# A change to a kernel

A Trainium2 kernel in raw Bass. Each change is traced through the code before it is run; then its result is given, and at the end why.

## The kernel

This version passes the check below. Parts that the changes do not touch are left out, as marked.

~~~python
from contextlib import ExitStack
import concourse.bass as bass
from concourse import mybir
F32 = mybir.dt.float32
F32R = mybir.dt.float32r
I32 = mybir.dt.int32
ALU = mybir.AluOpType
ACT = mybir.ActivationFunctionType
AX = mybir.AxisListType
P = 128
B, S, D = 8, 512, 256
H, HD = 16, 16
DH = 1024
QT = S // P
DT = D // P
HT = DH // P
QUAD = 4
NQUAD = H // QUAD
SPLIT = 4 * HD
ROWS = SPLIT + 2
VW = HD + 1
VX = 288
EPS = 1e-5
PIECE = 1024
BEHIND = 2
STAGES = 6
SCALE = 1.0 / float(S) ** 0.5
RSQRT_SEED = float(0x5F3759DF)
TINY = 1e-30
NEWTON = 3
STEPS = NQUAD * QT
RING = 4
LAG = 2
X_AT = 5
MAXES = H * QT // 2
SAFE_SQUARES = 1e34
PAIRS = 2 * H
UNITS = H
X2_CUT = 3 * P
KB = 1024
def build_program(nc, x, xT, wqT, wkT, wvT, bqk, bv, gamma, beta, w1T, w2T, h1T, h2T, scales,
                  w3T, s3, ident, out):
    base = (nc.sbuf_base + 63) // 64 * 64
    top = [base]
    def place(name, shape, dt, at=None):
        size = 4
        for n in shape[1:]:
            size *= n
        where = top[0] if at is None else at
        if at is None:
            top[0] += (size + 31) // 32 * 32
        return nc.alloc_sbuf_tensor_at(name, shape, dt, offset=where)
    def both(name, shape, at=None):
        rounded = place(name, shape, F32R, at)
        return rounded, rounded[:].bitcast(F32)
    W1 = place("w1", [P, DT, DH], F32R)
# ... lines 57 to 60 left out
    WQ = place("wq", [P, DT, D], F32)
    WK = place("wk", [P, DT, D], F32)
    WV = place("wv", [P, DT, D], F32)
    A = top[0]
    hidA_hi, hidA_hif = both("hidA_hi", [P, HT, S])
    hidA_full = place("hidA_full", [P, HT, S], F32, top[0])
    hidA_lo, hidA_lof = both("hidA_lo", [P, HT, S])
    Z = place("z", [P, QT, D], F32, A)
    XB = place("x_plus_beta", [P, QT, D], F32, A + 4 * KB)
    PM = place("diag_probs", [P, 2, QUAD, P], F32, A + 24 * KB)
    QKlo, QKlo_f = both("qk_lo", [P, 2 * DT, S], A + 8 * KB)
    QKf = place("qk_full", [P, 2 * DT, S], F32, A + 16 * KB)
    QKhi, QKhi_f = both("qk_hi", [P, 2 * DT, S], A + 24 * KB)
    C = top[0]
    hidC_hi, hidC_hif = both("hidC_hi", [P, HT, S])
    hidC_full = place("hidC_full", [P, HT, S], F32, top[0])
    hidC_lo, hidC_lof = both("hidC_lo", [P, HT, S])
    X2hi, X2hif = both("x2T_hi", [P, DT, S], C)
    X2lo, X2lof = both("x2T_lo", [P, DT, S], C + 4 * KB)
    SIL = place("gate", [P, 2, S], F32, C + 8 * KB)
    PT = place("probsT", [P, RING, QUAD, S], F32, C)
    SQ = place("qk_squares", [P, 2 * DT, S], F32, C + 24 * KB)
    RAW = [place(f"raw_weights{n}", [P, PIECE], F32, at) for n, at in enumerate(
        (C, C + 4 * KB, C + 8 * KB, C + 12 * KB, A, A + 4 * KB))]
    ABS = place("raw_weights_lost", [P, 2, PIECE], F32, C + 16 * KB)
    XT = place("xT_sb", [P, DT, S], F32)
    ZB = place("z_blocks", [P, HD, 2 * HD], F32)
    ST, ST_f = both("stacks", [P, 2, QUAD, 2, S])
    VXT = place("v_ones", [P, QT, VX], F32)
    X = place("x_tok", [P, QT, D], F32)
    Vm = place("v_negative", [P, QT, D], F32, top[0])
    T1 = place("scaled_y", [P, QT, D], F32, top[0])
    OUT = place("out_tok", [P, QT, D], F32)
    GAM = place("gamma_b", [P, D], F32)
    BET = place("beta_b", [P, D], F32)
    BV = place("bv_b", [P, D], F32)
    S3 = place("s3_b", [P, D], F32)
    ID = place("ident_sb", [P, P], F32)
    MASK = place("mask", [P, P], F32)
    ONE = place("ones_col", [P, 32], F32)
    WB = place("w_chunk", [P, 2, S], F32)
    BQK = place("bqk", [P, 2 * DT], F32)
    SC = place("scales", [P, 4, HT], F32)
    NEGM = place("neg_max", [P, 2, P], F32)
    MROW, MROW_f = both("max_rows", [MAXES, 2, 2, P])
    QSUM = place("qk_square_sums", [P, 2 * DT], F32)
    QSUM1 = place("qk_square_sum", [P, 1], F32)
    TABLE = place("table_loads", [P, 2], F32)
    GRANT = place("guard_skipped", [P, STEPS + 1], F32)
    REC = place("rec", [P, HD], F32)
    STAT = place("stats", [P, QT, 6], F32)
    MV = place("mean_var", [P, QT, 2], F32)
    NV = place("neg_half_var", [P, QT], F32)
    NY = place("rstd", [P, QT], F32)
    NY_i = NY[:].bitcast(I32)
    NT = place("newton_tmp", [P, QT], F32)
    LOST = place("lost", [P, 32], F32)
    LOST1 = place("lost_row", [P, 1], F32)
    ONESF = place("ones_f", [P, 1], F32)
    FLAG = place("inexact", [1, 1], I32)
    UNBOUNDED = place("scores_unbounded", [1, 1], I32)
    assert top[0] <= nc.sbuf_usable_end, top[0] - nc.sbuf_usable_end
    qk_rows = nc.dram_tensor("qk_rows", [4, D, 2, S], F32, kind="Internal").ap()
    max_rows = nc.dram_tensor("max_rows_d", [2, H * QT * P], F32, kind="Internal").ap()
    with ExitStack() as ctx:
        PS = ctx.enter_context(nc.psum_tensor("PS", [P, 8, 512], F32))
        def sem(name):
            return ctx.enter_context(nc.semaphore(name))
        consts_in, qk_w_in, v_w_in, bqk_in = sem("consts_in"), sem("qk_w_in"), sem("v_w_in"), sem("bqk_in")
        piece_in = [sem(f"piece_in{n}") for n in range(STAGES)]
        xT_in, x_in = sem("xT_in"), sem("x_in")
        stack_in = [sem("stack_in0"), sem("stack_in1")]
        chunk_in = [sem("chunk_in0"), sem("chunk_in1")]
        rows_stored, max_stored, out_stored = sem("rows_stored"), sem("max_stored"), sem("out_stored")
        consts_set, masks_set = sem("consts_set"), sem("masks_set")
        w_rounded, lost, lost_summed = sem("w_rounded"), sem("lost"), sem("lost_summed")
        lost_row_summed, lost_all_summed = sem("lost_row_summed"), sem("lost_all_summed")
        flag_set = sem("flag_set")
        qk_proj, v_proj = sem("qk_proj"), sem("v_proj")
        qk_biased = sem("qk_biased")
        qk_split = sem("qk_split")
        squared, squares_summed = sem("squared"), sem("squares_summed")
        range_known = sem("range_known")
        v_taken, v_step, v_ready = sem("v_taken"), sem("v_step"), sem("v_ready")
        scored = sem("scored")
        maxed = sem("maxed")
        max_turned = sem("max_turned")
        max_hi_done, max_split = sem("max_hi_done"), sem("max_split")
# ... lines 149 to 165 left out
        def per_batch(body):
            for b in range(B):
                body(b, b == 0, b == B - 1)
        def after(engine, s, b, n, count):
            value = n * b + count
            if value > 0:
                engine.wait_ge(s, value)
        LOADS_S, LOADS_T = 32, 32
        IN_PER_BATCH = 2 * LOADS_S + 2 * LOADS_T
        def after_stack(engine, b, group, transposed):
            had = (2 * LOADS_S + (group // 2) * LOADS_T + LOADS_T) if transposed else (group // 2 + 1) * LOADS_S
            after(engine, stack_in[group % 2], b, IN_PER_BATCH, had)
        def step(layer, m, k):
            return ((layer - 2) * HT + m) * HT + k
        UNIT_AT = {2 + 7 * u + 2 * (u // (UNITS // 2)): u for u in range(UNITS)}
        TURN_AT = {58: 0, 116: 1}
        def bank1(m, which):
            return 4 + (2 * m + 2 + which) % 4
        def bank23(m):
            return 4 + (m + 2) % 4
        def bank_qk(n):
            return (6, 7, 0, 1)[n]
        START_BANKS = (0, 4)
        CHUNKS = 2 * HT + 2 * 2 * HT + QT * 4
        def x2_part(part):
            if part == 0:
                return PS[:, 4:4 + DT, 0:X2_CUT], slice(0, X2_CUT)
            return PS[:, 6, 0:DT * P].rearrange("p (c s) -> p c s", c=DT), slice(X2_CUT, S)
        PIECES = [(src, w, k, PIECE // w.shape[2])
                  for src, w in ((w1T, W1), (w2T, W2), (h1T, G1), (h2T, G2), (w3T, W3))
                  for k in range(0, w.shape[1], PIECE // w.shape[2])]
        N_CONSTS = 6
        @block.sync
        def _(sp):
# ... lines 200 to 207 left out
            def load_stacks(b, group, transposed):
                n, back = 2 * H, 2 * QUAD * (group - 1)
                if group >= 2:
                    if transposed:
                        after(sp, scoredT, b, n, back)
                    else:
                        after(sp, scored, b, UNITS, back // 2)
                elif transposed:
                    after(sp, scored, b, UNITS, back // 2 + UNITS)
                else:
                    after(sp, scoredT, b, n, back)
                if group == 0 and not transposed:
                    after(sp, rows_stored, b, 8 * 16, 8 * 16)
                rows = qk_rows.rearrange("r (d h) a s -> (r d) h a s", d=HD)
                if not transposed:
                    for side in range(2):
                        heads = group * QUAD + 2 * side
                        sp.dma_start(ST_f[side * SPLIT:(side + 1) * SPLIT, group % 2, :, 0, :],
                                     rows[:, heads:heads + 2, :, :].rearrange("p h a s -> p (h a) s")).then_inc(
                                         stack_in[group % 2], 16)
                else:
                    sp.dma_start(ST_f[0:SPLIT, group % 2, :, :, :],
                                 rows[:, group * QUAD:(group + 1) * QUAD, :, :]).then_inc(stack_in[group % 2], 16)
                    if group % 2 == 0:
                        after(sp, max_stored, b, 32, 16 * (group // 2 + 1))
                    sp.dma_start(ST_f[SPLIT:ROWS, group % 2, :, 0, :],
                                 max_rows[:, group * QUAD * S:(group + 1) * QUAD * S].rearrange(
                                     "r (h s) -> r h s", h=QUAD)).then_inc(stack_in[group % 2], 16)
            def store_rows(b):
                for part, done, products in ((QKhi_f, qk_biased, ((0, 1), (0, 2))), (QKlo_f, qk_split, ((2, 3), (1, 3)))):
                    for a in range(2):
                        after(sp, done, b, 2 * DT, (a + 1) * DT)
                        for r in products[a]:
                            sp.dma_start(qk_rows[r, :, a, :].rearrange("(t p) s -> p t s", p=P),
                                         part[:, a * DT:(a + 1) * DT, :]).then_inc(rows_stored, 16)
            def chunks(b, first, count, source):
                for c in range(first, first + count):
                    after(sp, chunk_used, b, CHUNKS, c - 1)
                    src, shape = source(c - first)
                    sp.dma_start(WB[:, c % 2, 0:shape[0] * shape[1]].rearrange("p (k m) -> p k m", m=shape[1]),
                                 src).then_inc(chunk_in[c % 2], 16)
            def store_max(b, half):
                after(sp, max_split, b, 2, half + 1)
                sp.dma_start(max_rows[:, half * MAXES * P:(half + 1) * MAXES * P].rearrange("r (q p) -> q r p", p=P),
                             MROW_f[:, half, :, :]).then_inc(max_stored, 16)
            def start_attention(b):
                store_max(b, 0)
                load_stacks(b, 0, True)
                store_max(b, 1)
            def feed_forward(b, last, general):
                def hidden(src, m):
                    return lambda c: (src.rearrange("(k p) m -> p k m", p=P)[:, 4 * c:4 * c + 4, m * P:(m + 1) * P], (4, P))
                def head_group(g):
                    if not last:
                        load_stacks(b + 1, g, False)
# ... lines 263 to 287 left out
                    c0 += 4
            store_rows(0)
            for g in range(NQUAD):
                load_stacks(0, g, False)
            start_attention(0)
            def attention(b, first, last):
                if not last:
                    after(sp, v_proj, b, QT, QT)
                    sp.dma_start(XT[:], xT[(b + 1) * D:(b + 2) * D, :].rearrange("(t p) s -> p t s", p=P)).then_inc(xT_in, 16)
                load_stacks(b, 1, True)
                load_stacks(b, 2, True)
                after(sp, out_ready, b, QT, 0)
                sp.dma_start(X[:], x[b * S:(b + 1) * S, :].rearrange("(t p) d -> p t d", p=P)).then_inc(x_in, 16)
                if not first:
                    sp.dma_start(out[(b - 1) * S:b * S, :].rearrange("(t p) d -> p t d", p=P), OUT[:]).then_inc(out_stored, 16)
                load_stacks(b, 3, True)
                if not last:
                    store_rows(b + 1)
            def from_first_feed_forward(general):
                def body(b, first, last):
                    if not first:
                        attention(b, first, last)
                    feed_forward(b, last, general)
                per_batch(body)
            attention(0, True, False)
            sp.wait_ge(flag_set, 1)
            inexact = sp.value_load(FLAG[0:1, 0:1], min_val=0, max_val=1)
            with sp.If(inexact):
                from_first_feed_forward(True)
            with sp.Else():
                from_first_feed_forward(False)
# ... lines 319 to 322 left out
            sp.wait_ge(max_stored, 2 * 16 * B)
        @block.gpsimd
        def _(pool):
            nc.gpsimd.memset(MASK[:], 1.0).then_inc(masks_set, 1)
            nc.gpsimd.memset(ONE[:], 0.0).then_inc(masks_set, 1)
            pool.wait_ge(masks_set, 2)
            nc.gpsimd.affine_select(out=MASK[:], in_=MASK[:], compare_op=ALU.is_ge, fill=0.0, base=0,
                                    pattern=[[-1, P]], channel_multiplier=1).then_inc(masks_set, 1)
            nc.gpsimd.memset(ONE[:, HD:HD + 1], 1.0).then_inc(masks_set, 1)
            def low_part(n_before, b, full, hi, lo, m):
                after(pool, hi_done, b, 3 * HT, n_before + m + 1)
                nc.gpsimd.tensor_tensor(lo[:, m, :], full[:, m, :], hi[:, m, :], ALU.subtract).then_inc(lo_done, 1)
            def masks(b, s):
                kt = s % QT
                if s == 0:
                    after(pool, y_done, b, QT, 0)
                after(pool, probs_ready, b, 2 * STEPS, 2 * s + 2)
                after(pool, pv_done, b, STEPS, s - 1)
                nc.gpsimd.tensor_tensor(PM[:, s % 2, :, :], PT[:, s % RING, :, kt * P:(kt + 1) * P],
                                        MASK[:].rearrange("p (a m) -> p a m", a=1).to_broadcast([P, QUAD, P]),
                                        ALU.mult).then_inc(diag_ready, 1)
            def split_qk(b):
                for n in range(2 * DT):
                    after(pool, qk_biased, b, 2 * DT, n + 1)
                    nc.gpsimd.tensor_tensor(QKlo[:, n, :], QKf[:, n, :], QKhi_f[:, n, :],
                                            ALU.subtract).then_inc(qk_split, 1)
            def body(b, first, last):
                for s in range(STEPS):
                    masks(b, s)
                    if s == X_AT:
                        after(pool, x_in, b, 16, 16)
                        nc.gpsimd.tensor_tensor(XB[:], X[:], BET[:].rearrange("p (a d) -> p a d", a=1).to_broadcast(
                            [P, QT, D]), ALU.add).then_inc(beta_added, 1)
                if not last:
                    split_qk(b + 1)
                for m in range(HT):
                    low_part(0, b, hidA_full, hidA_hif, hidA_lo, m)
                for m in range(HT):
                    low_part(HT, b, hidC_full, hidC_hif, hidC_lo, m)
                for m in range(HT):
                    low_part(2 * HT, b, hidA_full, hidA_hif, hidA_lo, m)
            split_qk(0)
            for n in range(len(PIECES)):
                _, w, k, kts = PIECES[n]
                raw = RAW[n % STAGES][:].rearrange("p (k m) -> p k m", k=kts)
                pool.wait_ge(w_rounded, n + 1)
                nc.gpsimd.tensor_tensor(raw, raw, w[:, k:k + kts, :].bitcast(F32), ALU.subtract).then_inc(lost, 1)
            pool.wait_ge(consts_in, 16 * N_CONSTS)
            per_batch(body)
        @block.scalar
        def _(act):
            def take_x2_hi(b, part):
                after(act, x2_turned, b, 2, part + 1)
                src, dst = x2_part(part)
                nc.scalar.activation(X2hi[:, :, dst], src, ACT.Identity).then_inc(x2_hi_done, 1)
            def bias_qk(b, parts):
                for n in parts:
                    after(act, qk_proj, b, 2 * DT, n + 1)
                    nc.scalar.activation(QKf[:, n, :], PS[:, bank_qk(n), :], ACT.Identity,
                                         bias=BQK[:, n:n + 1])
                    nc.scalar.activation(QKhi[:, n, :], PS[:, bank_qk(n), :], ACT.Identity,
                                         bias=BQK[:, n:n + 1]).then_inc(qk_biased, 1)
            def square_qk(b, n):
                after(act, qk_biased, b, 2 * DT, n + 1)
                nc.scalar.activation(SQ[:, n, :], QKhi_f[:, n, :], ACT.Square,
                                     accum_out=QSUM[:, n:n + 1]).then_inc(squared, 1)
            def load_piece(n):
                src, w, k, kts = PIECES[n]
                act.dma_start(RAW[n % STAGES][:].rearrange("p (k m) -> p k m", k=kts),
                              src.rearrange("(k p) m -> p k m", p=P)[:, k:k + kts, :]).then_inc(piece_in[n % STAGES], 16)
            def round_piece(n):
                _, w, k, kts = PIECES[n]
                act.wait_ge(piece_in[n % STAGES], 16 * (n // STAGES + 1))
                nc.scalar.activation(w[:, k:k + kts, :], RAW[n % STAGES][:].rearrange("p (k m) -> p k m", k=kts),
                                     ACT.Identity).then_inc(w_rounded, 1)
            def sum_lost(n):
                act.wait_ge(lost, n + 1)
                if n >= 2:
                    act.wait_ge(lost_summed, n - 1)
                nc.scalar.activation(ABS[:, n % 2, :], RAW[n % STAGES][:], ACT.Abs,
                                     accum_out=LOST[:, n:n + 1]).then_inc(lost_summed, 1)
            def body(b, first, last):
                for s in range(STEPS):
                    for pair in range(2):
                        after(act, scoredT, b, 2 * STEPS, 2 * s + pair + 1)
                        if s >= RING:
                            after(act, pv_done, b, STEPS, s - RING + 1)
                        nc.scalar.activation(PT[:, s % RING, 2 * pair:2 * pair + 2, :],
                                             PS[:, 2 * pair:2 * pair + 2, :], ACT.Exp,
                                             scale=SCALE).then_inc(exp_done, 1)
                if not last:
                    bias_qk(b + 1, range(DT))
                take_x2_hi(b, 0)
                if not last:
                    bias_qk(b + 1, range(DT, 2 * DT))
                take_x2_hi(b, 1)
                nc.scalar.activation(TABLE[:, 0:1], ONESF[:], ACT.Silu)
                for m in range(HT):
                    after(act, ffn1, b, 2 * HT, 2 * m + 1)
                    if m >= 2:
                        after(act, up_done, b, HT, m - 1)
                    nc.scalar.activation(SIL[:, m % 2, :], PS[:, bank1(m, 0), :], ACT.Silu,
                                         scale=SC[:, 0, m:m + 1]).then_inc(gate_done, 1)
                    if m < 2 * DT and not last:
                        square_qk(b + 1, m)
                for layer, full in ((2, hidC_full), (3, hidA_full)):
                    for m in range(HT):
                        after(act, ffn23, b, 2 * HT, (layer - 2) * HT + m + 1)
                        nc.scalar.activation(full[:, m, :], PS[:, bank23(m), :], ACT.Gelu,
                                             scale=SC[:, layer, m:m + 1]).then_inc(gelu_done, 1)
                if not last:
                    nc.scalar.activation(TABLE[:, 1:2], ONESF[:], ACT.Exp)
            act.wait_ge(consts_set, 1)
            nc.scalar.activation(TABLE[:, 0:1], ONESF[:], ACT.Identity)
            act.dma_start(WQ[:], wqT.rearrange("(t p) m -> p t m", p=P)).then_inc(qk_w_in, 16)
            act.dma_start(BQK[:], bqk).then_inc(bqk_in, 16)
            for n in range(STAGES):
                load_piece(n)
            act.wait_ge(bqk_in, 16)
            bias_qk(0, range(2 * DT))
            for n in range(2 * DT):
                square_qk(0, n)
            act.wait_ge(consts_in, 16 * N_CONSTS)
            for n in range(len(PIECES) + BEHIND):
                if n < len(PIECES):
                    round_piece(n)
                if n >= BEHIND:
                    sum_lost(n - BEHIND)
                if 0 <= n - BEHIND < len(PIECES) - STAGES:
                    act.wait_ge(lost_summed, n - BEHIND + 1)
                    load_piece(n - BEHIND + STAGES)
            act.wait_ge(lost_summed, len(PIECES))
            per_batch(body)
        @block.vector
        def _(dve):
            nc.vector.memset(ONESF[:], 1.0).then_inc(consts_set, 1)
            nc.vector.memset(ST_f[SPLIT:ROWS, :, :, 1, :], 1.0).then_inc(consts_set, 1)
            nc.vector.memset(VXT[:], 1.0).then_inc(consts_set, 1)
            nc.vector.memset(NEGM[:], 0.0).then_inc(consts_set, 1)
            def take_v(b):
                after(dve, v_proj, b, QT, QT)
                after(dve, pv_done, b, STEPS, 0)
                nc.vector.tensor_tensor(
                    v_part(slice(0, QT)),
                    PS[:, 2:4, :].rearrange("p a (t h e) -> p (a t) h e", t=2, e=HD),
                    BV[:].rearrange("p (a h e) -> p a h e", a=1, e=HD).to_broadcast([P, QT, H, HD]),
                    ALU.add).then_inc(v_taken, 1)
            def v_part(t):
                return VXT[:, t, 0:H * VW].rearrange("p t (h e) -> p t h e", e=VW)[:, :, :, 0:HD]
            def guard_v(b, t):
                after(dve, v_taken, b, 1, 1)
                if t == 0:
                    after(dve, out_stored, b, 16, -16)
                v, negative = v_part(slice(t, t + 1)), Vm[:, t:t + 1, :].rearrange("p t (h e) -> p t h e", e=HD)
                nc.vector.tensor_scalar(negative, v, 0.0, None, ALU.min).then_inc(v_step, 1)
                after(dve, v_step, b, QT, t + 1)
                nc.vector.scalar_tensor_tensor(out=v, in0=v, scalar=0.0, in1=negative,
                                               op0=ALU.max, op1=ALU.add).then_inc(v_ready, 1)
            def row_max(b, unit, bank=0):
                i, half = divmod(unit, 2)
                after(dve, scored, b, UNITS, unit + 1)
                for side in range(2):
                    h = i // 2 * QUAD + i % 2 + 2 * side
                    at = h % (H // 2) * QT + 2 * half
                    nc.vector.tensor_reduce(NEGM[:, h // (H // 2), at:at + 2],
                                            PS[:, bank + 2 * side:bank + 2 * side + 2, :], AX.X, ALU.max,
                                            negate=True).then_inc(maxed, 1)
            def sum_squares(b):
                after(dve, squared, b, 2 * DT, 2 * DT)
                nc.vector.tensor_reduce(QSUM1[:], QSUM[:], AX.X, ALU.add).then_inc(squares_summed, 1)
            def split_max(b, half):
                after(dve, max_turned, b, 2, half + 1)
                after(dve, max_stored, b, 32, 0)
                nc.vector.tensor_copy(MROW[:, half, 0, :], PS[0:MAXES, 0, 0:P]).then_inc(max_hi_done, 1)
                if half == 0:
                    nc.vector.tensor_scalar(UNBOUNDED[:], PS[0:1, 0, P:P + 1], SAFE_SQUARES, 0.0,
                                            ALU.is_le, ALU.is_equal).then_inc(range_known, 1)
                after(dve, max_hi_done, b, 2, half + 1)
                nc.vector.tensor_tensor(MROW[:, half, 1, :], PS[0:MAXES, 0, 0:P], MROW_f[:, half, 0, :],
                                        ALU.subtract).then_inc(max_split, 1)
            def guard(b, s, bounded):
                if bounded:
                    after(dve, exp_done, b, 2 * STEPS, 2 * s + 2)
                    nc.vector.memset(GRANT[:, s:s + 1], 0.0).then_inc(probs_ready, 2)
                    return
                for pair in range(2):
                    after(dve, exp_done, b, 2 * STEPS, 2 * s + pair + 1)
                    p = PT[:, s % RING, 2 * pair:2 * pair + 2, :]
                    nc.vector.tensor_scalar(p, p, 0.0, None, ALU.max).then_inc(probs_ready, 1)
            def take_z(b, g):
                after(dve, pv_done, b, STEPS, QT * (g + 1))
                nc.vector.transpose(ZB[:], PS[:, 4 + g % 2, :].rearrange("p (r c) -> p c r", c=HD)).then_inc(zT_taken, 1)
                after(dve, zT_taken, b, NQUAD, g + 1)
                nc.vector.tensor_scalar(REC[:].rearrange("p (c e) -> p c e", e=1), ZB[:, :, HD:HD + 1], TINY, None,
                                        ALU.max).then_inc(rec_done, 1)
                after(dve, rec_done, b, 2 * NQUAD, 2 * g + 1)
                nc.vector.reciprocal(REC[:], REC[:]).then_inc(rec_done, 1)
                after(dve, rec_done, b, 2 * NQUAD, 2 * g + 2)
                nc.vector.tensor_tensor(
                    Z[:, g, :].rearrange("p (c e) -> p c e", e=HD), ZB[:, :, 0:HD],
                    REC[:].rearrange("p (c e) -> p c e", e=1).to_broadcast([P, HD, HD]), ALU.mult).then_inc(z_taken, 1)
            def rstd(tiles, step, b, n, count, meanwhile=None):
                done = [count]
                y, nv, t = NY[:, tiles], NV[:, tiles], NT[:, tiles]
                one = tiles.stop - tiles.start == 1
                def then(ins, wait=True):
                    done[0] += 1
                    ins.then_inc(step, 1)
                    if wait:
                        after(dve, step, b, n, done[0])
                then(nc.vector.tensor_scalar(y, MV[:, tiles, 1], EPS, None, ALU.add))
                then(nc.vector.tensor_scalar(nv, y, -0.5, None, ALU.mult), False)
                then(nc.vector.tensor_scalar(NY_i[:, tiles], NY_i[:, tiles], -0.5, RSQRT_SEED, ALU.mult, ALU.add), False)
                if meanwhile is not None:
                    then(meanwhile(), False)
                after(dve, step, b, n, done[0])
                for _ in range(NEWTON):
# ... lines 540 to 545 left out
                    then(nc.vector.scalar_tensor_tensor(out=y, in0=t, scalar=1.5, in1=y,
                                                        op0=ALU.add, op1=ALU.mult))
                return done[0]
            def normalize(src, dst, t):
                return nc.vector.tensor_scalar(dst[:, t, :], src[:, t, :], MV[:, t, 0:1], NY[:, t:t + 1],
                                               ALU.subtract, ALU.mult)
            RS1, RS = 3 + 2 * NEWTON, 3 + 3 * NEWTON
            N_NORM = 2 + RS1
            N_TILE = 2 * N_NORM + 3
            N12 = QT * N_TILE
            def norm_steps(b, count):
                n = [count]
                def then(ins, wait=True):
                    n[0] += 1
                    ins.then_inc(norm_step, 1)
                    if wait:
                        after(dve, norm_step, b, N12, n[0])
                return n, then
            def statistics(src, t, b, n, then, meanwhile=None):
                then(nc.vector.bn_stats(STAT[:, t, :], src[:, t, :]))
                nc.vector.memset(NT[:, t:t + 1], 0.0)
                then(nc.vector.bn_aggr(MV[:, t, :], STAT[:, t, :]))
                n[0] = rstd(slice(t, t + 1), norm_step, b, N12, n[0], meanwhile)
            def first_norm(b, t):
                n, then = norm_steps(b, t * N_TILE)
                after(dve, z_taken, b, NQUAD, t + 1)
                if t == 0:
                    after(dve, x_in, b, 16, 16)
                then(nc.vector.tensor_tensor(Z[:, t, :], Z[:, t, :], X[:, t, :], ALU.add))
                statistics(Z, t, b, n, then, lambda: nc.vector.scalar_tensor_tensor(
                    out=Z[:, t, :], in0=Z[:, t, :], scalar=MV[:, t, 0:1], in1=GAM[:], op0=ALU.subtract, op1=ALU.mult))
                if t == 0:
                    after(dve, beta_added, b, 1, 1)
                then(nc.vector.scalar_tensor_tensor(out=X[:, t, :], in0=Z[:, t, :], scalar=NY[:, t:t + 1],
                                                    in1=XB[:, t, :], op0=ALU.mult, op1=ALU.add), False)
                assert n[0] == t * N_TILE + N_TILE - N_NORM
            def second_norm(b, t):
                n, then = norm_steps(b, t * N_TILE + N_TILE - N_NORM)
                after(dve, norm_step, b, N12, n[0])
                statistics(X, t, b, n, then)
                assert n[0] == (t + 1) * N_TILE
                normalize(X, X, t).then_inc(x2_ready, 1)
            def split_x2(b):
                for part in range(2):
                    after(dve, x2_hi_done, b, 2, part + 1)
                    src, dst = x2_part(part)
                    nc.vector.tensor_tensor(X2lo[:, :, dst], src, X2hif[:, :, dst], ALU.subtract).then_inc(x2_split, 1)
            N_LAST = 3 * QT + RS
            def add_y(b, tiles, back=0):
                for t in tiles:
                    if t == 0:
                        after(dve, x2_ready, b, QT, QT)
                        after(dve, out_stored, b, 16, 0)
                    after(dve, y_done, b, QT, t + 1 - QT * back)
                    nc.vector.tensor_tensor(T1[:, t, :], PS[:, bank23(t), 0:D], S3[:], ALU.mult).then_inc(y_taken, 1)
                    after(dve, y_taken, b, QT, t + 1 - QT * back)
                    nc.vector.tensor_tensor(X[:, t, :], X[:, t, :], T1[:, t, :], ALU.add).then_inc(last_step, 1)
                    after(dve, last_step, b, N_LAST, 2 * t + 1 - N_LAST * back)
                    nc.vector.bn_stats(STAT[:, t, :], X[:, t, :]).then_inc(last_step, 1)
# ... lines 605 to 617 left out
            def attention(b, first, bounded):
                for s in range(STEPS):
                    guard(b, s, bounded)
                    if LAG - 1 <= s < LAG + 2 and not first:
                        last_norm(b, (s - LAG + 1,))
                    g, ago = divmod(s - (QT - 1 + LAG), QT)
                    if ago == 0 and g >= 0:
                        take_z(b, g)
                    if ago == 1 and g >= 0:
                        first_norm(b, g)
                    if ago == 2 and g >= 0:
                        second_norm(b, g)
                for g in range(NQUAD):
                    last_ago = STEPS - 1 - (QT - 1 + LAG) - QT * g
                    if last_ago < 0:
                        take_z(b, g)
                    if last_ago < 1:
                        first_norm(b, g)
                    if last_ago < 2:
                        second_norm(b, g)
            def body(b, first, last):
                after(dve, range_known, b, 1, 1)
                nc.vector.memset(GRANT[:, STEPS:], 0.0)
                unbounded = dve.value_load(UNBOUNDED[0:1, 0:1], min_val=0, max_val=1)
                with dve.If(unbounded):
                    attention(b, first, False)
                with dve.Else():
                    attention(b, first, True)
                split_x2(b)
                if not last:
                    take_v(b + 1)
                for m in range(HT):
                    after(dve, gate_done, b, HT, m + 1)
                    after(dve, ffn1, b, 2 * HT, 2 * m + 2)
                    if m == 0 and not last:
                        after(dve, qk_split, b, 2 * DT, 4 * DT)
                    if m == 4 and not last:
                        sum_squares(b + 1)
                        after(dve, rows_stored, b, 8 * 16, 16 * 16)
                    nc.vector.scalar_tensor_tensor(out=hidA_full[:, m, :], in0=PS[:, bank1(m, 1), :],
                                                   scalar=SC[:, 1, m:m + 1], in1=SIL[:, m % 2, :],
                                                   op0=ALU.mult, op1=ALU.mult).then_inc(up_done, 1)
                    after(dve, up_done, b, HT, m + 1)
                    nc.vector.tensor_copy(hidA_hi[:, m, :], hidA_full[:, m, :]).then_inc(hi_done, 1)
                for layer, full, hi in ((2, hidC_full, hidC_hi), (3, hidA_full, hidA_hi)):
                    for m in range(HT):
                        if not last:
                            for n in range(step(layer, m, 0), step(layer, m, HT)):
                                if n in TURN_AT:
                                    split_max(b + 1, TURN_AT[n])
                                if n in UNIT_AT:
                                    row_max(b + 1, UNIT_AT[n])
                        after(dve, gelu_done, b, 2 * HT, (layer - 2) * HT + m + 1)
                        nc.vector.tensor_copy(hi[:, m, :], full[:, m, :]).then_inc(hi_done, 1)
                        if not last and layer == 2 and m < QT:
                            guard_v(b + 1, m)
                add_y(b, range(QT - 1))
                if last:
                    last_norm(B)
            dve.wait_ge(consts_in, 16 * N_CONSTS)
            dve.wait_ge(consts_set, 4)
            take_v(0)
            for t in range(QT):
                guard_v(0, t)
            sum_squares(0)
            for half in range(2):
                for unit in range(half * UNITS // 2, (half + 1) * UNITS // 2):
                    row_max(0, unit, START_BANKS[unit % 2])
                split_max(0, half)
            dve.wait_ge(lost_summed, len(PIECES))
            nc.vector.tensor_reduce(LOST1[:], LOST[:, 0:len(PIECES)], AX.X, ALU.add).then_inc(lost_row_summed, 1)
            dve.wait_ge(lost_all_summed, 1)
            nc.vector.tensor_scalar(FLAG[:], PS[0:1, 7, 0:1], 0.0, None, ALU.not_equal).then_inc(flag_set, 1)
            per_batch(body)
        @block.tensor
        def _(pe):
            def project(b, parts):
                after(pe, xT_in, b, 16, 16)
                for n in parts:
                    if n == 0:
                        after(pe, y_taken, b, QT, -QT)
                    if n == DT:
                        after(pe, exp_done, b, 2 * STEPS, 0)
                    w, c = (WQ, WK)[n // DT], n % DT
                    for k in range(DT):
                        ins = nc.tensor.matmul(PS[:, bank_qk(n), :], w[:, k, c * P:(c + 1) * P], XT[:, k, :],
                                               start=(k == 0), stop=(k == DT - 1))
                    ins.then_inc(qk_proj, 1)
            def project_v(b, tiles):
                if b == 0:
                    pe.wait_ge(v_w_in, 16)
                for t in tiles:
                    for k in range(DT):
                        ins = nc.tensor.matmul(PS[:, 2 + t // 2, t % 2 * D:(t % 2 + 1) * D],
                                               XT[:, k, t * P:(t + 1) * P], WV[:, k, :],
                                               start=(k == 0), stop=(k == DT - 1))
                    ins.then_inc(v_proj, 1)
            def row_scores(b, unit, behind_turn=False, banks=(0,)):
# ... lines 716 to 719 left out
                if unit == 0:
                    after(pe, qk_biased, b, 2 * DT, 2 * DT)
                    after(pe, v_taken, b, 1, 1)
                elif unit >= len(banks):
                    after(pe, maxed, b, PAIRS, 2 * (unit - len(banks) + 1))
                if behind_turn:
                    after(pe, max_split, b, 2, 1)
                for n, qt in enumerate((2 * half, 2 * half + 1)):
                    for side in range(2):
                        rows = slice(side * SPLIT, (side + 1) * SPLIT)
                        ins = nc.tensor.matmul(PS[:, banks[unit % len(banks)] + 2 * side + n, :],
                                               ST[rows, group % 2, slot, 0, qt * P:(qt + 1) * P],
                                               ST[rows, group % 2, slot + 1, 0, :],
                                               start=True, stop=True)
                ins.then_inc(scored, 1)
            def keep_warm(bank, products):
                for _ in range(products):
                    nc.tensor.matmul(PS[:, bank, :], W1[:, 0, 0:P], W1[:, 0, 0:512], start=True, stop=True)
            def turn_max(b, half, pairs):
                after(pe, maxed, b, PAIRS, pairs)
                if half == 0:
                    after(pe, squares_summed, b, 1, 1)
                    nc.tensor.matmul(PS[0:1, 0, P:P + 1], QSUM1[:], ONESF[:], start=True, stop=True)
                nc.tensor.transpose(PS[:, 0, 0:P], NEGM[:, half, :], ID[:]).then_inc(max_turned, 1)
            def scores_T(b, s):
                g, kt = divmod(s, QT)
                if kt == 0:
                    after_stack(pe, b, g, True)
                for pair in range(2):
                    if s:
                        after(pe, exp_done, b, 2 * STEPS, 2 * s + pair - 1)
                    else:
                        after(pe, max_split, b, 2, 2)
                        after(pe, maxed, b, PAIRS, PAIRS)
                    for j in (2 * pair, 2 * pair + 1):
                        ins = nc.tensor.matmul(PS[:, j, :], ST[0:ROWS, g % 2, j, 1, kt * P:(kt + 1) * P],
                                               ST[0:ROWS, g % 2, j, 0, :], start=True, stop=True)
                    ins.then_inc(scoredT, 1)
            def values(b, s):
                g, kt = divmod(s, QT)
                bank = 4 + g % 2
                if kt == 0:
                    if g < 2:
                        after(pe, y_taken, b, QT, g - 1)
                    else:
                        after(pe, zT_taken, b, NQUAD, g - 1)
                after(pe, probs_ready, b, 2 * STEPS, 2 * s + 2)
                after(pe, v_ready, b, QT, QT)
                lo, hi = kt * P, (kt + 1) * P
                for j in range(QUAD):
                    nc.tensor.matmul(PS[32 * j:32 * j + 32, bank, lo:S], ONE[:, 0:32],
                                     PT[:, s % RING, j, lo:S], start=(kt == 0), stop=False,
                                     skip_group_check=True)
                if kt:
                    for j in range(QUAD):
                        h = g * QUAD + j
                        nc.tensor.matmul(PS[32 * j:32 * j + 32, bank, 0:lo], VXT[:, kt, VW * h:VW * h + 32],
                                         PT[:, s % RING, j, 0:lo], start=False, stop=False,
                                         skip_group_check=True)
                after(pe, diag_ready, b, STEPS, s + 1)
                for j in range(QUAD):
                    h = g * QUAD + j
                    ins = nc.tensor.matmul(PS[32 * j:32 * j + HD, bank, lo:hi], VXT[:, kt, VW * h:VW * h + HD],
                                           PM[:, s % 2, j, :], start=False, stop=(kt == QT - 1),
                                           skip_group_check=True)
                ins.then_inc(pv_done, 1)
# ... lines 786 to 797 left out
            def feed_forward(b, last, general):
                chunk = [0]
                def beside(n):
                    if last:
                        return
                    if n in TURN_AT:
                        turn_max(b + 1, TURN_AT[n], (TURN_AT[n] + 1) * H)
                    if n in UNIT_AT:
                        row_scores(b + 1, UNIT_AT[n], behind_turn=UNIT_AT[n] == UNITS // 2)
                def product(out, kts, weights, data, when, signal, per_chunk, swapped=False, meanwhile=None):
                    for k in range(kts):
                        if meanwhile is not None:
# ... lines 810 to 828 left out
                    if general:
                        nc.tensor.drain().then_inc(chunk_used, 1)
                for m in range(HT):
                    for which, w in ((0, W1), (1, W2)):
# ... lines 833 to 838 left out
                        product(PS[:, bank1(m, which), :], DT, lambda k: w[:, k, m * P:(m + 1) * P],
                                lambda k: (X2hi[:, k, :], X2lo[:, k, :], X2hif[:, k, :], X2lof[:, k, :]),
                                None, ffn1, DT)
                for layer, w, (hi, lo, hif, lof) in (
                        (2, G1, (hidA_hi, hidA_lo, hidA_hif, hidA_lof)),
                        (3, G2, (hidC_hi, hidC_lo, hidC_hif, hidC_lof))):
                    for m in range(HT):
                        if layer == 2 and m < 4:
                            after(pe, (gate_done, up_done)[m % 2], b, HT, 7 + m // 2)
                        else:
                            after(pe, gelu_done, b, 2 * HT, (layer - 2) * HT + m - 3)
                        product(PS[:, bank23(m), :], HT, lambda k: w[:, k, m * P:(m + 1) * P],
                                lambda k: (hi[:, k, :], lo[:, k, :], hif[:, k, :], lof[:, k, :]),
                                (layer - 2) * HT if m == 0 else None, ffn23, 4,
                                meanwhile=lambda k: beside(step(layer, m, k)))
                for t in range(QT):
                    if not last and t * LAG % QT == 0:
                        scores_T(b + 1, t * LAG // QT)
                    tok = slice(t * P, (t + 1) * P)
                    after(pe, gelu_done, b, 2 * HT, HT + 5 + t)
                    product(PS[:, bank23(t), 0:D], HT, lambda k: W3[:, k, :],
                            lambda k: (hidA_hi[:, k, tok], hidA_lo[:, k, tok], hidA_hif[:, k, tok], hidA_lof[:, k, tok]),
                            2 * HT if t == 0 else None, y_done, 2, swapped=True)
            pe.wait_ge(qk_w_in, 16 * 2)
            project(0, range(2 * DT))
# ... lines 864 to 866 left out
            for half in range(2):
                for unit in range(half * UNITS // 2, (half + 1) * UNITS // 2):
                    row_scores(0, unit, behind_turn=unit == UNITS // 2, banks=START_BANKS)
                if half == 1:
                    pe.wait_ge(w_rounded, 1)
                    after(pe, maxed, 0, PAIRS, PAIRS - 2)
                    keep_warm(START_BANKS[UNITS % 2], 5)
                turn_max(0, half, (half + 1) * H)
            keep_warm(4, 3)
            for s in range(LAG):
                scores_T(0, s)
                keep_warm(4, 2)
            pe.wait_ge(lost_row_summed, 1)
            nc.tensor.matmul(PS[0:1, 7, 0:1], LOST1[:], ONESF[:], start=True, stop=True).then_inc(lost_all_summed, 1)
            pe.wait_ge(masks_set, 4)
            def attention(b):
                for s in range(LAG, STEPS):
                    scores_T(b, s)
                    values(b, s - LAG)
                for s in range(STEPS - LAG, STEPS):
                    values(b, s)
            def next_projections(b, last):
                if not last:
                    project(b + 1, range(DT))
                else:
                    keep_warm(7, 8)
                turn_x2(b, 0, last)
                if not last:
                    project(b + 1, range(DT, 2 * DT))
                    project_v(b + 1, range(QT - 1))
                else:
                    keep_warm(7, 32)
                turn_x2(b, 1, last)
                if not last:
                    project_v(b + 1, range(QT - 1, QT))
                else:
                    keep_warm(7, 4)
            def from_first_feed_forward(general):
                def body(b, first, last):
                    if not first:
                        attention(b)
                    next_projections(b, last)
                    feed_forward(b, last, general)
                per_batch(body)
            attention(0)
            pe.wait_ge(flag_set, 1)
            inexact = pe.value_load(FLAG[0:1, 0:1], min_val=0, max_val=1)
            pe.wait_ge(w_rounded, len(PIECES))
            with pe.If(inexact):
                from_first_feed_forward(True)
            with pe.Else():
                from_first_feed_forward(False)
_INS = {
# ... lines 920 to 923 left out
def kernel(L0_attn_embedded, L0_attn_Wq, L0_attn_bq, L0_attn_Wk, L0_attn_bk, L0_attn_Wv, L0_attn_bv,
# ... lines 925 to 930 left out
    def turned(w):
        return np.ascontiguousarray(np.asarray(w).T)
    def dim_major(w):
        w = np.asarray(w)
        return w.reshape(H, HD, *w.shape[1:]).swapaxes(0, 1).reshape(w.shape)
    def by_partition(*vectors):
        return np.ascontiguousarray(np.concatenate([np.asarray(v).reshape(-1, P) for v in vectors]).T)
# ... lines 938 to 951 left out
    args = {name: nc.dram_tensor(name + "_dram", shape, F32, kind="ExternalInput").ap()
            for name, shape in _INS.items()}
    args["out"] = nc.dram_tensor("out_dram", (B * S, D), F32, kind="ExternalOutput").ap()
# ... lines 955 to 958 left out
~~~

## The check

Each version is built for the chip and then run in the instruction-level simulator with its race detector on. The run must end, and the outputs must be finite and agree with the reference within bounds. A version can fail by a data race, a semaphore race, a deadlock, NaN or inf, wrong values, a read of memory that it has not written, or a refusal by the build. The simulator fills memory that was never written with NaN and refuses most reads of bytes that still belong to an earlier tile. The race detector takes semaphore waits and drains, with what follows from them, as order. Queue order serves between TensorE's matmuls and transposes, except in the row-tile case below; on another engine it does not order a compute instruction's write after an earlier compute instruction's read, whatever the distance. It also counts as data races, when nothing orders them, two engines on one PSUM bank and 32-partition quadrant, reads included; two matmuls from different row tiles of one tiling mode into one bank and quadrant; and two Pool instructions in which different Q7 cores both read or both write the same 16 partitions, the cores being counted from each operand's start partition. A wait on an engine's compute instruction covers its earlier compute instructions. Most reads of SBUF or PSUM bytes last written under another tensor's name are refused, padding included.

## Change 1, to the kernel above

~~~diff
--- before.py
+++ after.py
@@ -4,6 +4,8 @@
 F32 = mybir.dt.float32
 F32R = mybir.dt.float32r
 I32 = mybir.dt.int32
+U16 = mybir.dt.uint16
+BF16 = mybir.dt.bfloat16
 ALU = mybir.AluOpType
 ACT = mybir.ActivationFunctionType
 AX = mybir.AxisListType
@@ -22,8 +24,7 @@
 VX = 288
 EPS = 1e-5
 PIECE = 1024
-BEHIND = 2
-STAGES = 6
+STAGES = 3
 SCALE = 1.0 / float(S) ** 0.5
 RSQRT_SEED = float(0x5F3759DF)
 TINY = 1e-30
@@ -32,6 +33,7 @@
 RING = 4
 LAG = 2
 X_AT = 5
+SUMMED_AT = 11
 MAXES = H * QT // 2
 SAFE_SQUARES = 1e34
 PAIRS = 2 * H
@@ -80,9 +82,7 @@
     SIL = place("gate", [P, 2, S], F32, C + 8 * KB)
     PT = place("probsT", [P, RING, QUAD, S], F32, C)
     SQ = place("qk_squares", [P, 2 * DT, S], F32, C + 24 * KB)
-    RAW = [place(f"raw_weights{n}", [P, PIECE], F32, at) for n, at in enumerate(
-        (C, C + 4 * KB, C + 8 * KB, C + 12 * KB, A, A + 4 * KB))]
-    ABS = place("raw_weights_lost", [P, 2, PIECE], F32, C + 16 * KB)
+    JUNK = place("low_halves", [P, 2, PIECE], BF16, C + 16 * KB)
     XT = place("xT_sb", [P, DT, S], F32)
     ZB = place("z_blocks", [P, HD, 2 * HD], F32)
     ST, ST_f = both("stacks", [P, 2, QUAD, 2, S])
@@ -98,6 +98,7 @@
     ID = place("ident_sb", [P, P], F32)
     MASK = place("mask", [P, P], F32)
     ONE = place("ones_col", [P, 32], F32)
+    RAW = [place(f"raw_weights{n}", [P, PIECE], F32, at) for n, at in enumerate((A, A + 4 * KB, top[0]))]
     WB = place("w_chunk", [P, 2, S], F32)
     BQK = place("bqk", [P, 2 * DT], F32)
     SC = place("scales", [P, 4, HT], F32)
@@ -133,7 +134,7 @@
         chunk_in = [sem("chunk_in0"), sem("chunk_in1")]
         rows_stored, max_stored, out_stored = sem("rows_stored"), sem("max_stored"), sem("out_stored")
         consts_set, masks_set = sem("consts_set"), sem("masks_set")
-        w_rounded, lost, lost_summed = sem("w_rounded"), sem("lost"), sem("lost_summed")
+        w_rounded, lost_summed = sem("w_rounded"), sem("lost_summed")
         lost_row_summed, lost_all_summed = sem("lost_row_summed"), sem("lost_all_summed")
         flag_set = sem("flag_set")
         qk_proj, v_proj = sem("qk_proj"), sem("v_proj")
@@ -351,6 +352,8 @@
                     masks(b, s)
                     if s == X_AT:
                         after(pool, x_in, b, 16, 16)
+                        if b == 0:
+                            pool.wait_ge(lost_summed, len(PIECES))
                         nc.gpsimd.tensor_tensor(XB[:], X[:], BET[:].rearrange("p (a d) -> p a d", a=1).to_broadcast(
                             [P, QT, D]), ALU.add).then_inc(beta_added, 1)
                 if not last:
@@ -362,11 +365,6 @@
                 for m in range(HT):
                     low_part(2 * HT, b, hidA_full, hidA_hif, hidA_lo, m)
             split_qk(0)
-            for n in range(len(PIECES)):
-                _, w, k, kts = PIECES[n]
-                raw = RAW[n % STAGES][:].rearrange("p (k m) -> p k m", k=kts)
-                pool.wait_ge(w_rounded, n + 1)
-                nc.gpsimd.tensor_tensor(raw, raw, w[:, k:k + kts, :].bitcast(F32), ALU.subtract).then_inc(lost, 1)
             pool.wait_ge(consts_in, 16 * N_CONSTS)
             per_batch(body)
         @block.scalar
@@ -396,10 +394,10 @@
                 nc.scalar.activation(w[:, k:k + kts, :], RAW[n % STAGES][:].rearrange("p (k m) -> p k m", k=kts),
                                      ACT.Identity).then_inc(w_rounded, 1)
             def sum_lost(n):
-                act.wait_ge(lost, n + 1)
                 if n >= 2:
                     act.wait_ge(lost_summed, n - 1)
-                nc.scalar.activation(ABS[:, n % 2, :], RAW[n % STAGES][:], ACT.Abs,
+                halves = RAW[n % STAGES][:].bitcast(U16).rearrange("p (m two) -> p m two", two=2)
+                nc.scalar.activation(JUNK[:, n % 2, :], halves[:, :, 0], ACT.Identity,
                                      accum_out=LOST[:, n:n + 1]).then_inc(lost_summed, 1)
             def body(b, first, last):
                 for s in range(STEPS):
@@ -443,14 +441,13 @@
             for n in range(2 * DT):
                 square_qk(0, n)
             act.wait_ge(consts_in, 16 * N_CONSTS)
-            for n in range(len(PIECES) + BEHIND):
-                if n < len(PIECES):
-                    round_piece(n)
-                if n >= BEHIND:
-                    sum_lost(n - BEHIND)
-                if 0 <= n - BEHIND < len(PIECES) - STAGES:
-                    act.wait_ge(lost_summed, n - BEHIND + 1)
-                    load_piece(n - BEHIND + STAGES)
+            for n in range(len(PIECES)):
+                round_piece(n)
+                sum_lost(n)
+                if n + STAGES < len(PIECES):
+                    act.wait_ge(w_rounded, n + 1)
+                    act.wait_ge(lost_summed, n + 1)
+                    load_piece(n + STAGES)
             act.wait_ge(lost_summed, len(PIECES))
             per_batch(body)
         @block.vector
@@ -518,6 +515,8 @@
                 after(dve, rec_done, b, 2 * NQUAD, 2 * g + 1)
                 nc.vector.reciprocal(REC[:], REC[:]).then_inc(rec_done, 1)
                 after(dve, rec_done, b, 2 * NQUAD, 2 * g + 2)
+                if b == 0 and g == 0:
+                    dve.wait_ge(lost_summed, len(PIECES))
                 nc.vector.tensor_tensor(
                     Z[:, g, :].rearrange("p (c e) -> p c e", e=HD), ZB[:, :, 0:HD],
                     REC[:].rearrange("p (c e) -> p c e", e=1).to_broadcast([P, HD, HD]), ALU.mult).then_inc(z_taken, 1)
@@ -627,6 +626,12 @@
                         first_norm(b, g)
                     if ago == 2 and g >= 0:
                         second_norm(b, g)
+                    if first and s == SUMMED_AT:
+                        dve.wait_ge(lost_summed, len(PIECES))
+                        nc.vector.tensor_reduce(LOST1[:], LOST[:, 0:len(PIECES)], AX.X, ALU.add).then_inc(lost_row_summed, 1)
+                    if first and s == SUMMED_AT + 2:
+                        dve.wait_ge(lost_all_summed, 1)
+                        nc.vector.tensor_scalar(FLAG[:], PS[0:1, 7, 0:1], 0.0, None, ALU.not_equal).then_inc(flag_set, 1)
                 for g in range(NQUAD):
                     last_ago = STEPS - 1 - (QT - 1 + LAG) - QT * g
                     if last_ago < 0:
@@ -684,10 +689,6 @@
                 for unit in range(half * UNITS // 2, (half + 1) * UNITS // 2):
                     row_max(0, unit, START_BANKS[unit % 2])
                 split_max(0, half)
-            dve.wait_ge(lost_summed, len(PIECES))
-            nc.vector.tensor_reduce(LOST1[:], LOST[:, 0:len(PIECES)], AX.X, ALU.add).then_inc(lost_row_summed, 1)
-            dve.wait_ge(lost_all_summed, 1)
-            nc.vector.tensor_scalar(FLAG[:], PS[0:1, 7, 0:1], 0.0, None, ALU.not_equal).then_inc(flag_set, 1)
             per_batch(body)
         @block.tensor
         def _(pe):
@@ -876,13 +877,14 @@
             for s in range(LAG):
                 scores_T(0, s)
                 keep_warm(4, 2)
-            pe.wait_ge(lost_row_summed, 1)
-            nc.tensor.matmul(PS[0:1, 7, 0:1], LOST1[:], ONESF[:], start=True, stop=True).then_inc(lost_all_summed, 1)
             pe.wait_ge(masks_set, 4)
             def attention(b):
                 for s in range(LAG, STEPS):
                     scores_T(b, s)
                     values(b, s - LAG)
+                    if b == 0 and s - LAG == SUMMED_AT:
+                        pe.wait_ge(lost_row_summed, 1)
+                        nc.tensor.matmul(PS[0:1, 7, 0:1], LOST1[:], ONESF[:], start=True, stop=True).then_inc(lost_all_summed, 1)
                 for s in range(STEPS - LAG, STEPS):
                     values(b, s)
             def next_projections(b, last):
~~~

### Trace

1. The hunks in order.
 - Imports: U16 and BF16 names.
 - Constants: BEHIND goes, STAGES 6→3, SUMMED_AT = 11.
 - Layout: RAW leaves C..C+16 KB; JUNK [P,2,1024] BF16 at C+16 KB replaces ABS. RAW[0], RAW[1] at A and A+4 KB, RAW[2] at the `top[0]` in front of WB.
 - Semaphore `lost` removed.
 - Pool: at b=0, s=X_AT a wait on `lost_summed`; the subtract loop is removed.
 - Scalar: `sum_lost` sums the low uint16 halves; the piece loop is rewritten.
 - Vector: a wait in `take_z(0, 0)`; LOST1 at s=11 and FLAG at s=13 of the first attention, instead of before `per_batch`.
 - Tensor: the bank 7 LOST1 matmul moves after `values(0, 11)`.

2. Sizes. RAW is 1024×4 = 4 KB. A..A+4 KB is RAW[0], A+4..A+8 KB is RAW[1]. QKlo starts at A+8 KB, QKf at A+16 KB, QKhi at A+24 KB, so the first projections are not touched. The tuple is evaluated before `place`, and an explicit `at` does not move `top[0]`; RAW[2] therefore covers exactly WB's 2×512×4 = 4 KB. No SBUF growth. JUNK is 2×1024×2 = 4 KB, C+16..C+20 KB; SQ starts at C+24 KB. PT covers C..C+32 KB.

3. Piece count: W1 2, W2 2, G1 8, G2 8, W3 8/4 = 2, total 22. LOST has 32 columns, and 22 are written before `LOST[:, 0:len(PIECES)]` is read.

4. Piece loop by hand. Before it, `load_piece` runs for 0, 1, 2. n=0: wait `piece_in[0]` ≥ 16, round, sum, wait `w_rounded` ≥ 1 and `lost_summed` ≥ 1, then load 3 into RAW[0]. n=10: slot 1, `piece_in[1]` ≥ 16·4 = 64 (pieces 1, 4, 7, 10), then load 13 after both counts reach 11. n=18 loads piece 21 into slot 0; n=21 waits `piece_in[0]` ≥ 128, eight loads of 0, 3, ..., 21. Each slot has one DMA in flight with its own semaphore, so no count can be filled by another load. Both readers of the slot have completed before the refill: closed by the two `act.wait_ge` lines.

5. JUNK reuse: sum n waits `lost_summed` ≥ n-1, meaning sums 0..n-2 are finished, and n-2 is the last user of slot n%2. The exp writes over JUNK and SQ follow `act.wait_ge(lost_summed, len(PIECES))`, which also covers the earlier squares on the same engine.

6. Is the new ACTIVATE legal and meaningful? `RAW[...][:].bitcast(U16)` is [P,2048]; split as (m two), index 0 gives [P,1024] at step 2 elements, start 2-byte aligned. The operand is in SBUF, the output is bf16 in SBUF and the accumulator column is fp32, so no low-precision accumulator is present and the PSUM narrow-write rule is not involved. The Trainium skill (ScalarE activation tables) says that the accumulator output adds fp32 results along the free dim. Half 0 is the low half of each little-endian word. Each value is 0..65535; 1024 of them stay below 2^26, all non-negative, so nothing cancels: the sum is zero exactly when all low halves are zero. The bytes read were written by the DMA under the same tensor.

7. Does the flag change meaning? The old test was raw minus the F32R value. The new one asks whether the weight is a bf16 value. Would a zero now be reported where rounding loses bits? That needs F32R to drop bits above the low 16. A weight that needs more than bf16 but fits F32R now selects the general path, which should remain correct. The general product lines are left out; they are unchanged.

8. Who overwrites RAW[0]? Z, first in `take_z(0, 0)`. The wait `dve.wait_ge(lost_summed, len(PIECES))` stands directly before the Z write; the last round precedes the last sum on ScalarE and is covered. RAW[1]: XB, written by Pool at s=5 after the same wait. The first read of each is after its own write. Later hidA writes come after.

9. Who overwrites RAW[2]? WB chunks by SP, only in `from_first_feed_forward(True)`, after `sp.wait_ge(flag_set, 1)`. flag_set follows lost_all_summed, lost_row_summed and lost_summed = 22, so the chain reaches ScalarE's last read.

10. Pool's removed loop used `w_rounded`; does PM at A+24 KB now race with QKhi readers? `masks(0, 0)` waits `probs_ready` ≥ 2, which follows exp, which follows the squares. The row stores that read QKhi are covered by `rows_stored` ≥ 128 before the first stack load, which leads to scores and exp. Ordered. No printed wait on `lost` remains.

11. Deadlock over the moved flag. ScalarE's piece loop waits only on its DMAs and own counts, so Pool's and Vector's new waits are met. Vector at s=11: `guard` needs `exp_done` 24, hence `scores_T(11)`, issued before `values(9)`; then `second_norm(0, 1)`; then LOST1. PE at s=13: `scores_T(13)`, `values(11)` needing `probs_ready` 24 (guard 11) and `diag_ready` 12, then `lost_row_summed`, already due from Vector's s=11. Vector at s=13: guard 13 needs exp 13, `take_z(0, 2)` needs `pv_done` 12, which is `values(11)`; then `lost_all_summed`. The matmul follows without needing Vector's s=12 or 13. No cycle. Both branches of the bounded If hold the code, and only one runs, so each semaphore gets one increment.

12. Bank 7. Earlier users are projection n=1 and the row scores in banks 4..7; `scores_T(0, 0)` waited `maxed` = 32, and the scores followed `qk_biased`. During attention(0), scores_T uses banks 0..3 and values 4 and 5. `values(0, 11)` closes group 2 in bank 4, and the first-matmul clearing per the Trainium skill's PSUM page stays within bank 7, quadrant 0. Does project(1) write bank 7 while Vector reads it? PE waits `flag_set` ≥ 1 before `from_first_feed_forward`, so the read is finished. `last_norm` does not run with `first`.

13. Early PE work no longer waits on all pieces. `keep_warm` reads W1[:, 0, 0:512], which is piece 0, after `w_rounded` ≥ 1; W1 is next used after `w_rounded` = 22. VXT and ONE are covered by v_ready and `masks_set` 4.

14. SP in attention(0): its stack loads wait on scoredT only, and `store_rows(1)` waits for project(1), which PE reaches after flag_set, an event independent of SP at that point. No loop.

15. Weighing: every moved access has a closing wait. The riskiest is the Z write over RAW[0], closed by the wait in `take_z`; next, the uint16 view on ScalarE, for which no printed rule gives a refusal. The forecast is a pass, with remaining doubt on the builder's handling of the narrowing bitcast.

Verdict before the run: it passes the check (chance of passing: 90 in 100).

### Result

The version passed the check. It also gave the right result on a Trainium2 chip.

## Why change 1 passed

A near version read memory that it had not written, or went out of bounds:

~~~text
RuntimeError: Attempt to read data for sbuf tensor raw_weights0_82 (id: 39) accessed memory that's potentially conflicting with
  - v_negative_80 (line 54, 
~~~

From that version to this one:

~~~diff
--- before.py
+++ after.py
@@ -88,9 +88,7 @@
     ST, ST_f = both("stacks", [P, 2, QUAD, 2, S])
     VXT = place("v_ones", [P, QT, VX], F32)
-    RAW2_AT = top[0]
     X = place("x_tok", [P, QT, D], F32)
     Vm = place("v_negative", [P, QT, D], F32, top[0])
     T1 = place("scaled_y", [P, QT, D], F32, top[0])
-    RAW = [place("raw_weights0", [P, PIECE], F32, top[0])]
     OUT = place("out_tok", [P, QT, D], F32)
     GAM = place("gamma_b", [P, D], F32)
@@ -101,7 +99,6 @@
     MASK = place("mask", [P, P], F32)
     ONE = place("ones_col", [P, 32], F32)
-    RAW.append(place("raw_weights1", [P, PIECE], F32, top[0]))
+    RAW = [place(f"raw_weights{n}", [P, PIECE], F32, at) for n, at in enumerate((A, A + 4 * KB, top[0]))]
     WB = place("w_chunk", [P, 2, S], F32)
-    RAW.append(place("raw_weights2", [P, PIECE], F32, RAW2_AT))
     BQK = place("bqk", [P, 2 * DT], F32)
     SC = place("scales", [P, 4, HT], F32)
@@ -302,6 +299,4 @@
                 load_stacks(b, 2, True)
                 after(sp, out_ready, b, QT, 0)
-                if first:
-                    sp.wait_ge(lost_summed, len(PIECES))
                 sp.dma_start(X[:], x[b * S:(b + 1) * S, :].rearrange("(t p) d -> p t d", p=P)).then_inc(x_in, 16)
                 if not first:
@@ -358,4 +353,6 @@
                     if s == X_AT:
                         after(pool, x_in, b, 16, 16)
+                        if b == 0:
+                            pool.wait_ge(lost_summed, len(PIECES))
                         nc.gpsimd.tensor_tensor(XB[:], X[:], BET[:].rearrange("p (a d) -> p a d", a=1).to_broadcast(
                             [P, QT, D]), ALU.add).then_inc(beta_added, 1)
@@ -519,4 +516,6 @@
                 nc.vector.reciprocal(REC[:], REC[:]).then_inc(rec_done, 1)
                 after(dve, rec_done, b, 2 * NQUAD, 2 * g + 2)
+                if b == 0 and g == 0:
+                    dve.wait_ge(lost_summed, len(PIECES))
                 nc.vector.tensor_tensor(
                     Z[:, g, :].rearrange("p (c e) -> p c e", e=HD), ZB[:, :, 0:HD],
~~~

The change frees weight staging from Pool's subtract pass and parks the buffers on bytes used later. The easiest place to break it is the next tenant of each. RAW[0] lies at `A`, under Z; RAW[1] at `A + 4 * KB`, under XB; RAW[2] under WB. ScalarE rounds and sums every piece before its first exp of attention(0), so the Z and XB writes, which wait for results of those exps, already follow its last read. `take_z` also holds its first Z write with `dve.wait_ge(lost_summed, len(PIECES))`, Pool holds the XB add with the same count, and the general path's chunk loads come after `flag_set`, which follows `lost_summed`.

The near version placed `raw_weights0` at the same `top[0]` as `Vm = place("v_negative", ...)`. Each is 4 KB per partition, so they coincide. `guard_v(0, t)` writes Vm in the Vector prologue, waiting for `v_taken` and its own steps, never for `lost_summed`. The message names a read of `raw_weights0` against `v_negative`. The reader is likely ScalarE's rounding or summing of a piece whose bytes Vm had overwritten. The rule is the check's: most reads of bytes last written under another tensor's name are refused. Its wait before the X load did not cover Vm. The passing version moves RAW[0] to `A`, which has no writer until the guarded Z write, and so leaves Vm's bytes to Vm, T1 and OUT. What the near version would do on a chip is not run.

The trace in hindsight. The forecast was right. Step 8 decided it, with step 9 for WB, though the waits of step 8 repeat an order that `act.wait_ge(lost_summed, len(PIECES))` before the exps already gives, so step 15 overrates the risk of the Z write. Step 13 is false in "no longer waits on all pieces" as far as `scores_T(0, 1)` goes: it waits `exp_done` ≥ 1, and ScalarE issues that exp only after all 22 sums. It is also false in "W1 is next used after `w_rounded` = 22": the later `keep_warm(4, 3)` and `keep_warm(4, 2)` calls read W1 before that wait, but only piece 0, which is already rounded. Step 14 is false in "its stack loads wait on scoredT only": in attention(0), `load_stacks(b, 1, True)` waits `scored` ≥ 16 and group 2 also waits `max_stored` ≥ 32; both were due from earlier work, so the conclusion stands. The trace did not ask what else had shared staging space, such as Vm, but in this version RAW does not overlap it. The count of 22 rests on left-out W2, G1, G2 and W3 shapes, and step 9 on SP's partly left-out `feed_forward`. The pass settles the doubt about the uint16 view and, for the tested inputs, the new flag test.

To carry over. When staging buffers are laid over later tensors, list every tensor at each address, aliases such as `v_negative` included, and find for its first writer a wait on the staging buffer's last reader.
